# Gathering all four edge rounds with skipped rows and masked adds, in place of two masked rounds plus a zero-row gather and an accumulating gather

A Trainium2 kernel in raw Bass, reviewed for correctness before it was run.

## The reference

~~~python
import numpy as np
import jax
import jax.numpy as jnp
def _softmax(x, axis=-1):
    return jax.nn.softmax(x, axis=axis)
def _gelu(x):
    return jax.nn.gelu(x, approximate=True)
def _silu(x):
    return jax.nn.silu(x)
def _sigmoid(x):
    return jax.nn.sigmoid(x)
def _layernorm(x, axis=-1, eps=1e-05):
    m = jnp.mean(x, axis=axis, keepdims=True)
    v = jnp.var(x, axis=axis, keepdims=True)
    return (x - m) / jnp.sqrt(v + eps)
def _scatter_add(tgt, idx, src, axis=0):
    return tgt.at[idx].add(src)
def _segment_sum(src, seg, n):
    return jax.ops.segment_sum(src, seg, n)
kernel_name = 'mk_gnn_ffn_d1_gnn_r32_f92a8b'
def setup_inputs(seed: int=0):
    np.random.seed(seed)
    _w = jnp.asarray
    def _rec_inputs():
        import jax
        import jax.numpy as jnp
        _gk = jax.random.key(seed)
        x = -0.0003019 + 1 * jax.random.normal(jax.random.fold_in(_gk, 1), (10000, 1024), jnp.float32)
        src = jax.random.randint(jax.random.fold_in(_gk, 2), (5000,), 0, 10000, jnp.int32)
        dst = jnp.minimum((10000 * jax.random.uniform(jax.random.fold_in(_gk, 3), (5000,)) ** 2.0).astype(jnp.int32), 9999)
        _o = jnp.argsort(dst, stable=True)
        src = src[_o]
        dst = dst[_o]
        return (x, src, dst)
    x, src, dst = _rec_inputs()
    def _L0_gnn_setup():
        import jax, jax.numpy as jnp
        import numpy as np
        N = 625
        E = 10000
        D_IN = 1024
        D_OUT = 1024
        key = jax.random.key(seed)
        k1, k2, k3, k4 = jax.random.split(key, 4)
        x = jax.random.normal(k1, (N, D_IN), dtype=jnp.float32)
        edge_index = jax.random.randint(k2, (2, E), 0, N, dtype=jnp.int64)
        W = jax.random.normal(k3, (D_OUT, D_IN), dtype=jnp.float32) * (1.0 / np.sqrt(D_IN))
        b = jax.random.normal(k4, (D_OUT,), dtype=jnp.float32) * 0.01
        return {'x': x, 'edge_index': edge_index, 'W': W, 'b': b}
    _L0_gnn_all = _L0_gnn_setup()
    _L0_gnn_in = {k: v for k, v in _L0_gnn_all.items() if k in ('W', 'b')}
    del _L0_gnn_all
    def _L0_ffn_setup():
        import jax, jax.numpy as jnp
        import numpy as np
        B, S, D = (8, 128, 1024)
        E, R, K = (6, 16, 2)
        key = jax.random.key(seed)
        ks = jax.random.split(key, 9)
        sc = 0.02
        return {'x': jax.random.normal(ks[0], (B, S, D), jnp.float32), 'base_W': jax.random.normal(ks[1], (D, D), jnp.float32) * sc, 'base_b': jax.random.normal(ks[2], (D,), jnp.float32) * sc, 'shared_A': jax.random.normal(ks[3], (R, D), jnp.float32) * sc, 'shared_B': jax.random.normal(ks[4], (D, R), jnp.float32) * sc, 'routed_A': jax.random.normal(ks[5], (E, R, D), jnp.float32) * sc, 'routed_B': jax.random.normal(ks[6], (E, D, R), jnp.float32) * sc, 'router_W': jax.random.normal(ks[7], (E, D), jnp.float32) * sc, 'router_b': jax.random.normal(ks[8], (E,), jnp.float32) * sc}
    _L0_ffn_all = _L0_ffn_setup()
    _L0_ffn_in = {k: v for k, v in _L0_ffn_all.items() if k in ('base_W', 'base_b', 'shared_A', 'shared_B', 'routed_A', 'routed_B', 'router_W', 'router_b')}
    del _L0_ffn_all
    return {'x': x, 'src': src, 'dst': dst, 'L0_gnn_W': _L0_gnn_in['W'], 'L0_gnn_b': _L0_gnn_in['b'], 'L0_ffn_base_W': _L0_ffn_in['base_W'], 'L0_ffn_base_b': _L0_ffn_in['base_b'], 'L0_ffn_shared_A': _L0_ffn_in['shared_A'], 'L0_ffn_shared_B': _L0_ffn_in['shared_B'], 'L0_ffn_routed_A': _L0_ffn_in['routed_A'], 'L0_ffn_routed_B': _L0_ffn_in['routed_B'], 'L0_ffn_router_W': _L0_ffn_in['router_W'], 'L0_ffn_router_b': _L0_ffn_in['router_b']}
def reference(x, src, dst, L0_gnn_W, L0_gnn_b, L0_ffn_base_W, L0_ffn_base_b, L0_ffn_shared_A, L0_ffn_shared_B, L0_ffn_routed_A, L0_ffn_routed_B, L0_ffn_router_W, L0_ffn_router_b):
    import jax
    import jax.numpy as jnp
    def _L0_gnn_ref(x, edge_index, W, b):
        import jax, jax.numpy as jnp
        import numpy as np
        N = 625
        E = 10000
        D_IN = 1024
        D_OUT = 1024
        num_nodes = x.shape[0]
        self_idx = jnp.arange(num_nodes, dtype=edge_index.dtype)
        ei = jnp.concatenate([edge_index, jnp.stack([self_idx, self_idx], axis=0)], axis=1)
        row, col = (ei[0], ei[1])
        h = jnp.einsum('nd,od->no', x, W) + b
        deg = jnp.zeros((num_nodes,), dtype=h.dtype).at[row].add(1.0)
        deg_inv_sqrt = deg ** (-0.5)
        norm = deg_inv_sqrt[row] * deg_inv_sqrt[col]
        msg = norm[:, None] * h[col]
        out = jax.ops.segment_sum(msg, row, num_segments=num_nodes)
        return out
    def _L0_ffn_ref(x, base_W, base_b, shared_A, shared_B, routed_A, routed_B, router_W, router_b):
        import jax, jax.numpy as jnp
        import numpy as np
        B, S, D = (8, 128, 1024)
        E, R, K = (6, 16, 2)
        base_out = jax.lax.stop_gradient(jnp.einsum('bsi,oi->bso', x, base_W) + base_b)
        shared_out = jnp.einsum('bsr,or->bso', jnp.einsum('bsi,ri->bsr', x, shared_A), shared_B)
        logits = jnp.einsum('bsi,ei->bse', x, router_W) + router_b
        gate = jax.nn.softmax(logits, axis=-1)
        topk_w, topk_i = jax.lax.top_k(gate, K)
        sparse_w = jnp.sum(jax.nn.one_hot(topk_i, E, dtype=gate.dtype) * topk_w[..., None], axis=-2)
        sparse_w = sparse_w / (jnp.sum(sparse_w, axis=-1, keepdims=True) + 1e-06)
        h = jnp.einsum('bsi,eri->bser', x, routed_A)
        routed_outs = jnp.einsum('bser,eor->bseo', h, routed_B)
        routed_out = jnp.einsum('bseo,bse->bso', routed_outs, sparse_w)
        return base_out + shared_out + routed_out
    edge_index = jnp.stack([src, dst])
    x = x + _L0_gnn_ref(_layernorm(x, axis=-1), edge_index, L0_gnn_W, L0_gnn_b)
    x = x + _L0_ffn_ref(_layernorm(x, axis=-1)[None], L0_ffn_base_W, L0_ffn_base_b, L0_ffn_shared_A, L0_ffn_shared_B, L0_ffn_routed_A, L0_ffn_routed_B, L0_ffn_router_W, L0_ffn_router_b)[0]
    return x
_drawn_inputs = setup_inputs
def setup_inputs(seed=0):
    import zlib
    import numpy as np
    out = dict(_drawn_inputs(seed))
    spreads = {}
    factors = {'L0_gnn_b': 7.577,
     'L0_ffn_base_b': 4.218,
     'L0_ffn_router_W': 7.87,
     'L0_ffn_router_b': 200.0}
    for name, (base, spread) in spreads.items():
        noise = np.random.default_rng([zlib.crc32(name.encode()), seed]).standard_normal(out[name].shape)
        drawn = base * np.exp(spread * noise) if base else spread * noise
        out[name] = jnp.asarray(drawn.astype(out[name].dtype))
    for name, factor in factors.items():
        out[name] = (out[name] * factor).astype(out[name].dtype)
    return out
~~~

## The kernel before

This version passed the check below.

Parts that the change does not touch are left out, as marked.

~~~python
from contextlib import ExitStack
import concourse.bass as bass
from concourse import mybir
F32 = mybir.dt.float32
F32R = mybir.dt.float32r
BF16 = mybir.dt.bfloat16
I32 = mybir.dt.int32
U32 = mybir.dt.uint32
ALU = mybir.AluOpType
ACT = mybir.ActivationFunctionType
AX = mybir.AxisListType
P = 128
N = 10000
D = 1024
E = 5000
TILES = -(-N // P)
NPAD = TILES * P
CHUNKS = -(-E // P)
EPAD = CHUNKS * P
KB = D // P
HALF = 512
EXPERTS, RANK, TOPK = 6, 16, 2
ROUTED = RANK
LOGITS = RANK * (EXPERTS + 1)
HCOLS = LOGITS + EXPERTS
BCOLS = HCOLS + D
CUTS = [0, 380, 760, BCOLS]
KLOW = LOGITS + 1
LN_EPS = 1e-5
GATE_EPS = 1e-6
SPILLW = D + 1
FAR = 20000
ROUNDS, SKIPPED = 4, 2
LANE_SLOTS = TILES * ROUNDS
SLOTS = P * LANE_SLOTS
DEEP = 6
COMPARED = 16
RANK_AT, SCATTER_AT, BASE_AT = 4, 58, 68
class Chain:
    def __init__(self, sem):
        self.sem, self.at = sem, 0
    def link(self, eng, ins):
        self.at += 1
        ins.then_inc(self.sem, 1)
        eng.wait_ge(self.sem, self.at)
class LoopChain:
    def __init__(self, sem, per):
        self.sem, self.per, self.tile, self.at = sem, per, 0, 0
    def start(self, tile):
        self.tile, self.at = tile, 0
    def link(self, eng, ins):
        self.at += 1
        ins.then_inc(self.sem, 1)
        eng.wait_ge(self.sem, self.tile * self.per + self.at)
    def end(self):
        assert self.at == self.per, (self.at, self.per)
class Step:
    def __init__(self, k, q):
        self.k, self.q, self.i = k, q, DEEP * k + q
    def has(self, a):
        return not isinstance(self.i, int) or 0 <= self.i + a < TILES
    def tile(self, a):
        return self.i + a
    def mod(self, a, n):
        return (self.q + a) % n
    def uses(self, a, n):
        return self.k * (DEEP // n) + (self.q + a) // n + 1
def pipeline(eng, body, first, last, ahead):
# ... lines 69 to 90 left out
PIECES = rank_pieces()
RANK_PARTS = 1 + max(place for step in PIECES for _, _, _, place in step)
def gnn_ffn(nc, x, src, dst, w_t, b, base_t, b_low, router_b, out, deg_dram, spill_dram):
    h_dram = nc.dram_tensor("h_rows", (NPAD + P, D), F32).ap()
    r_dram = nc.dram_tensor("r_rows", (NPAD + P, D), F32).ap()
    slot_dram = nc.dram_tensor("slots", (SLOTS + EPAD, 1), I32).ap()
    with ExitStack() as ctx:
        def sem(name):
            return ctx.enter_context(nc.semaphore(name))
        def bank(name):
            return ctx.enter_context(nc.psum_tensor(name, [P, HALF], F32))
        base = -(-nc.sbuf_base // 64) * 64
        at = [base]
        size = {F32: 4, F32R: 4, I32: 4, U32: 4, BF16: 2}
        def place(name, shape, dt, offset=None):
            n = size[dt]
            for s in shape[1:]:
                n *= s
            here = at[0] if offset is None else offset
            if offset is None:
                at[0] += -(-n // 32) * 32
            return nc.alloc_sbuf_tensor_at(name, shape, dt, offset=here), here
        def sb(name, shape, dt, offset=None):
            return place(name, shape, dt, offset)[0]
        ident = sb("ident", [P, P], F32)
        rb_rows = sb("rb_rows", [P, EXPERTS], F32)
        before = sb("before", [P, EXPERTS, EXPERTS], F32)
        dis = sb("dis", [P, TILES], F32)
        dis2 = sb("dis2", [P, TILES], F32)
        sqd = sb("sqd", [P, TILES], F32)
        neg_half = sb("neg_half", [P, TILES], F32)
        offs = sb("offs", [P, TILES, ROUNDS], I32)
        taken = sb("taken", [P, TILES, SKIPPED], F32)
        row_now = [sb(f"row_now{q}", [P, ROUNDS], U32) for q in range(2)]
        tick = sb("tick", [P, 1], F32)
        tick_pool = sb("tick_pool", [P, 12], F32)
        tick_act = sb("tick_act", [P, 1], F32)
        spill_flag = sb("spill_flag", [1, 1], I32)
        spill_row = sb("spill_row", [P, CHUNKS], U32)
        spill_key = sb("spill_key", [P, CHUNKS], F32)
        lane = sb("lane", [P, 1], F32)
        st = sb("st", [P, 2, 6], F32)
# ... lines 133 to 197 left out
        xn = [sb(f"xn{q}", [P, D], F32) for q in range(5)]
        hrow = [sb(f"hrow{q}", [P, D], F32) for q in range(2)]
        b_rows = sb("b_rows", [P, D], F32)
        rows_end = at[0]
        at[0] = w_at
        acc = [sb(f"acc{q}", [P, D], F32) for q in range(DEEP)]
        z = [sb(f"z{q}", [P, D], F32) for q in range(2)]
        z_hi = [sb(f"z_hi{q}", [P, KB, P], F32R) for q in range(2)]
        z_lo = [sb(f"z_lo{q}", [P, KB, P], F32R) for q in range(2)]
        g = [[sb(f"g{q}{r}", [P, D], F32) for r in range(SKIPPED + 1)] for q in range(2)]
        here = at[0]
        at[0] = w_at + DEEP * 4 * D
        xg = sb("xg", [P, D], F32)
        ug = sb("ug", [P, D], F32)
        spill_diag, spill_ones, same, spill_low = (sb(n, [P, P], F32) for n in (
            "spill_diag", "spill_ones", "same", "spill_low"))
        key_now = sb("key_now", [P, 1], F32)
        earlier = sb("earlier", [P, 1], F32)
        target = sb("target", [P, 1], U32)
        assert at[0] <= w_end and here <= rows_end
        at[0] = rows_end
        slab = at[0] - base
        ctx.enter_context(nc.sbuf_tensor("slab", [P, slab // 4 + 16], F32))
        bt = [bank(f"bt{h}") for h in range(2)]
# ... lines 222 to 224 left out
        edges_in, edges_row_in, rows_in = sem("edges_in"), sem("edges_row_in"), sem("rows_in")
        w_in = [sem(f"w_in{k}") for k in range(KB)]
        base_in = [sem(f"base_in{k}") for k in range(KB)]
        bl_in = sem("bl_in")
        x_in = [sem(f"x_in{q}") for q in range(5)]
        h_stored = [sem(f"h_stored{q}") for q in range(2)]
        r_stored, zero_stored = sem("r_stored"), sem("zero_stored")
        slots_set, slots_put, slots_in = sem("slots_set"), sem("slots_put"), sem("slots_in")
        r_in = [sem(f"r_in{q}") for q in range(DEEP)]
        g_in = [[sem(f"g_in{q}{r}") for r in range(SKIPPED + 1)] for q in range(2)]
        g_full = [sem(f"g_full{q}") for q in range(2)]
        out_stored = [sem(f"out_stored{q}") for q in range(DEEP)]
        consts, zeroed, ident_ok, half_ok = (sem("consts"), sem("zeroed"), sem("ident_ok"),
                                             sem("half_ok"))
        w_hi_ok, w_lo_ok, rest_hi_ok, rest_lo_ok = (sem("w_hi_ok"), sem("w_lo_ok"),
                                                    sem("rest_hi_ok"), sem("rest_lo_ok"))
        ends_ok, ends_done = sem("ends_ok"), sem("ends_done")
        hot_ok, deg_done, deg_ok, dis_ok = (sem("hot_ok"), sem("deg_done"), sem("deg_ok"),
                                            sem("dis_ok"))
        edge_chain, rank_ok, slots_ok, tables_ok = (sem("edge_chain"), sem("rank_ok"),
# ... lines 245 to 252 left out
        row_copied, acc_stats_ok, acc_rstd_ok, acc_scales_ok = (
            sem("row_copied"), sem("acc_stats_ok"), sem("acc_rstd_ok"), sem("acc_scales_ok"))
        acc_chain, scale_chain = sem("acc_chain"), sem("scale_chain")
        z_ok, zt_done, z_hi_ok, z_lo_ok, h_done, logits_ok, exp_ok = (
            sem("z_ok"), sem("zt_done"), sem("z_hi_ok"), sem("z_lo_ok"), sem("h_done"),
# ... lines 258 to 269 left out
        def rows(t):
            return bass.ds(t * P, P)
        def part(q, v):
            a = HCOLS if v == 0 else 0
            return (bo[q][v][:, a:CUTS[v + 1] - CUTS[v]],
                    slice(CUTS[v] + a - HCOLS, CUTS[v + 1] - HCOLS))
        block = ctx.enter_context(nc.Block())
        @block.sync
        def _(sp):
# ... lines 279 to 290 left out
            load_x(2)
            for k in range(6, KB):
                load_w(k)
            load_x(3)
            sp.dma_start(b_rows[:], b.partition_broadcast(P)).then_inc(rows_in, 16)
            load_x(4)
            sp.dma_start(rb_rows[:], router_b.partition_broadcast(P)).then_inc(rows_in, 16)
            sp.dma_start(src_row_i[:], src.partition_broadcast(P)).then_inc(edges_row_in, 16)
            sp.dma_start(bl_raw[:], b_low).then_inc(bl_in, 16)
            sp.wait_ge(consts, 9)
            sp.dma_start(h_dram[NPAD:NPAD + P, :], zeros[:]).then_inc(zero_stored, 16)
            sp.dma_start(r_dram[NPAD:NPAD + P, :], zeros[:]).then_inc(zero_stored, 16)
            sp.dma_start(slot_dram[0:SLOTS, :].rearrange("(p s) a -> p (s a)", p=P),
                         offs[:].rearrange("p t r -> p (t r)")).then_inc(slots_set, 16)
            def store_rows(t):
                sp.wait_ge(h_ok, t + 1)
                sp.dma_start(h_dram[rows(t), :], hrow[t % 2][:]).then_inc(h_stored[t % 2], 16)
                sp.wait_ge(r_ok, t + 1)
                sp.dma_start(r_dram[rows(t), :], xn[t % 5][:]).then_inc(r_stored, 16)
# ... lines 310 to 312 left out
            for t in range(TILES + 1):
# ... lines 314 to 317 left out
                if t == BASE_AT - 1:
                    sp.wait_ge(slots_put, 16 * CHUNKS)
                    sp.dma_start(offs[:].rearrange("p t r -> p (t r)"),
                                 slot_dram[0:SLOTS, :].rearrange("(p s) a -> p (s a)", p=P)) \
                        .then_inc(slots_in, 16)
# ... lines 323 to 328 left out
            def step(s):
                if s.has(-1):
                    t = s.tile(-1)
# ... lines 332 to 334 left out
                if s.has(5):
                    a = s.mod(5, DEEP)
                    if s.has(-1):
                        sp.wait_ge(out_stored[a], 16 * (s.uses(5, DEEP) - 1))
                    sp.dma_start(acc[a][:], r_dram[rows(s.tile(5)), :]).then_inc(r_in[a], 16)
            sp.wait_ge(rows_ready, 1)
            pipeline(sp, step, -5, TILES, 5)
            for q in range(DEEP):
                sp.wait_ge(out_stored[q], 16 * ((TILES - 1 - q) // DEEP + 1))
            sp.wait_ge(slots_set, 16)
            sp.wait_ge(slots_in, 16)
        @block.gpsimd
        def _(pool):
            def carry_wait(n):
                nc.gpsimd.tensor_tensor(tick_pool[:, n:n + 1], neg_half[:, 0:1],
                                        neg_half[:, 0:1], ALU.mult)
            nc.gpsimd.memset(neg_half[:], -0.5).then_inc(half_ok, 1)
            nc.gpsimd.memset(ident[:], 0.0).then_inc(zeroed, 1)
            pool.wait_ge(zeroed, 1)
            nc.gpsimd.affine_select(out=ident[:], in_=ident[:], compare_op=ALU.not_equal, fill=1.0,
                                    base=0, pattern=[[-1, P]], channel_multiplier=1) \
                .then_inc(ident_ok, 1)
            nc.gpsimd.iota(iota_i[:], pattern=[[1, P]], base=0, channel_multiplier=0) \
                .then_inc(consts, 1)
            nc.gpsimd.iota(lane_i[:], pattern=[[0, 1]], base=0, channel_multiplier=1) \
                .then_inc(consts, 1)
            nc.gpsimd.iota(dump_i[:], pattern=[[P, CHUNKS]], base=SLOTS, channel_multiplier=1) \
                .then_inc(consts, 1)
            nc.gpsimd.iota(offs[:, :, 0:SKIPPED], pattern=[[0, TILES], [0, SKIPPED]], base=FAR,
                           channel_multiplier=0).then_inc(consts, 1)
            nc.gpsimd.iota(offs[:, :, SKIPPED:ROUNDS],
                           pattern=[[0, TILES], [0, ROUNDS - SKIPPED]], base=NPAD,
                           channel_multiplier=1).then_inc(consts, 1)
            nc.gpsimd.memset(zeros[:], 0.0).then_inc(consts, 1)
            nc.gpsimd.memset(hs[:], 1.0).then_inc(consts, 1)
            nc.gpsimd.memset(before[:], 1.0).then_inc(consts, 1)
            nc.gpsimd.memset(rank_parts[:], 0.0).then_inc(consts, 1)
            def rstd(t):
                pool.wait_ge(stats_ok, t + 1)
                nc.gpsimd.tensor_tensor(pw[:], pin[:], neg_half[:, 0:1], ALU.pow) \
                    .then_inc(rstd_ok, 1)
            pool.wait_ge(half_ok, 1)
            rstd(0)
            nc.gpsimd.memset(earlier_of[:], 1.0).then_inc(consts, 1)
            pool.wait_ge(consts, 10)
            rstd(1)
            nc.gpsimd.affine_select(out=earlier_of[:, CHUNKS, :], in_=earlier_of[:, CHUNKS, :],
                                    compare_op=ALU.is_gt, fill=0.0, base=0, pattern=[[-1, P]],
                                    channel_multiplier=1).then_inc(consts, 1)
            nc.gpsimd.affine_select(out=before[:], in_=before[:], compare_op=ALU.is_gt, fill=0.0,
                                    base=0, pattern=[[1, EXPERTS], [-1, EXPERTS]],
                                    channel_multiplier=0).then_inc(consts, 1)
            for t in range(TILES):
                if t == 2:
                    pool.wait_ge(deg_ok, 1)
                    nc.gpsimd.tensor_tensor(dis[:, 0:4], deg[:, 0:4], neg_half[:, 0:4], ALU.pow) \
                        .then_inc(dis_ok, 1)
# ... lines 392 to 396 left out
                if SCATTER_AT <= t < SCATTER_AT + CHUNKS // 5:
                    if t == SCATTER_AT:
                        pool.wait_ge(slots_set, 16)
                        pool.wait_ge(slots_ok, 1)
                        carry_wait(0)
                    for c in range(5 * (t - SCATTER_AT), 5 * (t - SCATTER_AT) + 5):
                        nc.gpsimd.indirect_dma_start(
                            slot_dram, bass.IndirectOffsetOnAxis(ap=slot_u[:, c:c + 1], axis=0),
                            dst_i[:, c:c + 1], None, bounds_check=SLOTS + EPAD - 1,
                            oob_is_err=True).then_inc(slots_put, 16)
            for q in range(2):
                pool.wait_ge(h_stored[q], 16 * ((TILES - 1 - q) // 2 + 1))
            pool.wait_ge(r_stored, 16 * TILES)
            pool.wait_ge(zero_stored, 32)
            pool.wait_ge(slots_in, 16)
            pool.wait_ge(tables_ok, 1)
            spills = pool.value_load(spill_flag[0:1, 0:1], min_val=0, max_val=1)
            with pool.If(spills > 0):
                nc.gpsimd.memset(spill_low[:], 1.0).then_inc(spill_zeroed, 1)
                nc.gpsimd.memset(xg[:], 0.0).then_inc(spill_zeroed, 1)
                pool.wait_ge(spill_zeroed, 2)
                nc.gpsimd.affine_select(out=spill_low[:], in_=spill_low[:], compare_op=ALU.is_gt,
                                        fill=0.0, base=0, pattern=[[-1, P]],
                                        channel_multiplier=1).then_inc(spill_low_ok, 1)
                nc.gpsimd.memset(spill_ones[:], 1.0).then_inc(spill_low_ok, 1)
                with pool.Fori(0, CHUNKS) as c:
                    nc.gpsimd.tensor_copy(row_now[0][:, 0:1], spill_row[:, bass.ds(c, 1)]) \
                        .then_inc(spill_copied, 1)
                    pool.wait_ge(spill_copied, c + 1)
                    carry_wait(1)
                    nc.gpsimd.indirect_dma_start(
                        xg[:], None, h_dram,
                        bass.IndirectOffsetOnAxis(ap=row_now[0][:, 0:1], axis=0),
                        bounds_check=NPAD - 1, oob_is_err=False).then_inc(spill_in, 16)
                    pool.wait_ge(spill_sum_ok, 2 * (c + 1))
                    carry_wait(2)
                    nc.gpsimd.indirect_dma_start(
                        r_dram, bass.IndirectOffsetOnAxis(ap=target[:, 0:1], axis=0), ug[:],
                        None, bounds_check=NPAD + P - 1, oob_is_err=True, compute_op=ALU.add) \
                        .then_inc(spill_added, 16)
                    pool.wait_ge(spill_added, 16 * (c + 1))
            carry_wait(3)
            pool.sem_inc(rows_ready, 1)
            def step(s):
                if s.has(3):
                    q = s.mod(3, 2)
                    pool.wait_ge(g_in[q][SKIPPED], 16 * s.uses(3, 2))
                    carry_wait(4 + 4 * (s.q % 2))
                    nc.gpsimd.indirect_dma_start(
                        g[q][SKIPPED][:], None, h_dram,
                        bass.IndirectOffsetOnAxis(ap=row_now[q][:, ROUNDS - 1:ROUNDS], axis=0),
                        bounds_check=NPAD + P - 1, oob_is_err=True, compute_op=ALU.add) \
                        .then_inc(g_full[q], 16)
                if s.has(2):
                    pool.wait_ge(acc_stats_ok, s.tile(2) + 1)
                    nc.gpsimd.tensor_tensor(pw[:], pin[:], neg_half[:, 0:1], ALU.pow) \
                        .then_inc(acc_rstd_ok, 1)
                if s.has(4):
                    t = s.tile(4)
                    q = s.mod(4, 2)
                    nc.gpsimd.tensor_copy(row_now[q][:], offs[:, bass.ds(t, 1), :]) \
                        .then_inc(row_copied, 1)
                    pool.wait_ge(row_copied, t + 1)
                    carry_wait(5 + 4 * (s.q % 2))
                    for r in (SKIPPED, 0, 1):
                        skips = r < SKIPPED
                        nc.gpsimd.indirect_dma_start(
                            g[q][r][:], None, h_dram,
                            bass.IndirectOffsetOnAxis(ap=row_now[q][:, r:r + 1], axis=0),
                            bounds_check=(NPAD if skips else NPAD + P) - 1,
                            oob_is_err=not skips).then_inc(g_in[q][r], 16)
            pipeline(pool, step, -4, TILES - 3, 5)
        @block.scalar
        def _(act):
            def normalise(t):
                act.wait_ge(x_in[t % 5], 16 * (t // 5 + 1))
                act.wait_ge(scales_ok, t + 1)
                if t >= 2:
                    act.wait_ge(ut_done, 2 * (t - 1))
                nc.scalar.activation(un[t % 2][:], xn[t % 5][:], ACT.Identity, bias=shift[:],
# ... lines 477 to 530 left out
            def step(s):
                if s.has(2):
                    n = s.tile(2)
# ... lines 534 to 538 left out
                if s.has(0):
                    act.wait_ge(logits_ok, s.tile(0) + 1)
                    nc.scalar.activation(ex[:], lg[:], ACT.Exp, accum_out=ex_sum[:]) \
                        .then_inc(exp_ok, 1)
                if s.has(1):
                    n = s.tile(1)
                    for h in range(2):
                        act.wait_ge(zt_done, 2 * n + h + 1)
                        if h == 0 and s.has(-1):
                            act.wait_ge(second_done, 3 * s.tile(0))
# ... lines 549 to 551 left out
                if s.has(0):
                    act.wait_ge(hst_done, s.tile(0) + 1)
# ... lines 554 to 557 left out
        def _(pe):
# ... lines 559 to 626 left out
            with pe.If(spills > 0):
                pe.wait_ge(spill_low_ok, 2)
                with pe.Fori(0, CHUNKS) as c:
                    pe.wait_ge(spill_diag_ok, c + 1)
                    nc.tensor.matmul(six[0][:, 0:P], spill_ones[:], spill_diag[:], start=True,
                                     stop=True).then_inc(spill_keys_done, 1)
                    pe.wait_ge(spill_in, 16 * (c + 1))
                    pe.wait_ge(spill_same_ok, c + 1)
# ... lines 635 to 645 left out
            def step(s):
                if s.has(0):
                    p = s.tile(0)
# ... lines 649 to 653 left out
                    if s.has(-2):
                        pe.wait_ge(out_ok, 3 * s.tile(-1))
                    second(s, 0, range(KB)).then_inc(h_done, 1)
                if s.has(1):
                    pe.wait_ge(z_ok, s.tile(1) + 1)
                    if s.has(-1):
                        pe.wait_ge(hs_lo_ok, s.tile(0))
                    transposes(z[s.mod(1, 2)], zt_done)
                if s.has(0):
                    p = s.tile(0)
# ... lines 664 to 667 left out
                    if s.has(1):
                        pe.wait_ge(z_lo_ok, 2 * s.tile(1) + 1)
# ... lines 670 to 673 left out
                    for v in range(3):
# ... lines 675 to 679 left out
                        nc.tensor.matmul(ps, hs_lo[:], bl_hi[:, cols], start=False, stop=True,
                                         skip_group_check=True).then_inc(second_done, 1)
            pipeline(pe, step, -1, TILES - 1, 5)
        @block.vector
        def _(dve):
# ... lines 685 to 715 left out
            def finish_rows(t):
# ... lines 717 to 725 left out
                nc.vector.scalar_tensor_tensor(hrow[t % 2][:], b_rows[:], dis[:, t:t + 1],
                                               hrow[t % 2][:], ALU.mult, ALU.add).then_inc(h_ok, 1)
                dve.wait_ge(h_ok, t + 1)
                nc.vector.scalar_tensor_tensor(xn[t % 5][:], xn[t % 5][:], sqd[:, t:t + 1],
                                               hrow[t % 2][:], ALU.mult, ALU.add).then_inc(r_ok, 1)
            def degrees():
                dve.wait_ge(ends_done, 1)
                nc.vector.tensor_copy(src_i[:], six[5][:, 0:CHUNKS])
                link(nc.vector.tensor_copy(dst_i[:], six[5][:, P:P + CHUNKS]))
                nc.vector.memset(tick[:], 0.0).then_inc(hot_ok, 1)
                dve.wait_ge(consts, 11)
                for v, (op, by) in enumerate([(ALU.logical_shift_right, 7),
                                              (ALU.bitwise_and, P - 1)]):
                    link(nc.vector.tensor_scalar(parts_i[:, v, :], src_i[:], by, None, op))
                link(nc.vector.tensor_copy(parts[:], parts_i[:]))
                link(nc.vector.tensor_copy(iota[:], iota_i[:]))
                nc.vector.tensor_tensor(
                    hot_tile[:], parts[:, 0, :].unsqueeze(2).to_broadcast([P, CHUNKS, TILES]),
                    iota[:, 0:TILES].unsqueeze(1).to_broadcast([P, CHUNKS, TILES]),
                    ALU.is_equal).then_inc(hot_ok, 1)
                nc.vector.tensor_tensor(
                    hot_local[:], parts[:, 1, :].unsqueeze(2).to_broadcast([P, CHUNKS, P]),
                    iota[:].unsqueeze(1).to_broadcast([P, CHUNKS, P]),
                    ALU.is_equal).then_inc(hot_ok, 1)
            def columns():
# ... lines 751 to 764 left out
            def slot_table():
# ... lines 766 to 777 left out
                link(nc.vector.tensor_tensor(slot[:], slot[:], real[:], ALU.mult))
                nc.vector.tensor_tensor(slot_u[:], slot[:], dump[:], ALU.add).then_inc(slots_ok, 1)
                nc.vector.tensor_reduce(over_max[:], over[:], AX.X, ALU.max).then_inc(max_ok, 1)
                link(nc.vector.tensor_scalar(srcs[:], srcs[:], lane[:], 1.0, ALU.add, ALU.add))
# ... lines 782 to 799 left out
            for t in range(TILES + 1):
# ... lines 801 to 806 left out
                if t == 2:
                    dve.wait_ge(deg_done, 1)
                    nc.vector.tensor_scalar(deg[:], bt[0][:, 0:TILES], 1.0, None, ALU.add) \
                        .then_inc(deg_ok, 1)
                    dve.wait_ge(deg_ok, 1)
                    link(nc.vector.reciprocal(dis2[:], deg[:]))
                if t + 1 < TILES:
                    low_rows(t + 1)
                if t == 2:
                    statistics(4)
                if t + 2 < TILES:
                    scales(t + 2)
                if t == 2:
                    finish_rows(0)
                    finish_rows(1)
                if t == RANK_AT - 1:
                    dve.wait_ge(consts, 12)
                    columns()
                if RANK_AT <= t < RANK_AT + len(PIECES):
                    compare(PIECES[t - RANK_AT])
                if t == SCATTER_AT - 1:
                    slot_table()
                if t == SCATTER_AT:
                    dve.wait_ge(max_done, 1)
                    link(nc.vector.tensor_reduce(over_max[0:1, :], bt[0][0:1, 0:P], AX.X, ALU.max))
                    nc.vector.tensor_copy(spill_flag[:], over_max[0:1, :]).then_inc(tables_ok, 1)
                if t == BASE_AT:
                    dve.wait_ge(slots_in, 16)
                    link(nc.vector.tensor_scalar(taken[:], offs[:, :, 0:SKIPPED], float(NPAD), None,
                                                 ALU.is_lt))
                if t == BASE_AT - 4:
                    dve.wait_ge(rest_hi_ok, 1)
                    nc.vector.tensor_tensor(bl_lo[:], bl_raw[:], bl_hi[:].bitcast(F32),
                                            ALU.subtract).then_inc(rest_lo_ok, 1)
                if BASE_AT + 2 <= t < BASE_AT + 2 + KB:
                    k = t - BASE_AT - 2
                    dve.wait_ge(rest_hi_ok, k + 2)
                    nc.vector.tensor_tensor(base_lo[:, k, :], base_raw[:, k, :],
# ... lines 845 to 847 left out
            with dve.If(spills > 0):
                spill = LoopChain(spill_chain, 3)
                pick = LoopChain(spill_pick, 5)
                dve.wait_ge(spill_low_ok, 2)
                with dve.Fori(0, CHUNKS) as c:
                    spill.start(c)
                    spill.link(dve, nc.vector.tensor_copy(key_now[:], spill_key[:, bass.ds(c, 1)]))
                    nc.vector.tensor_scalar(spill_diag[:], ident[:], key_now[:], None, ALU.mult) \
                        .then_inc(spill_diag_ok, 1)
                    dve.wait_ge(spill_keys_done, c + 1)
                    nc.vector.tensor_scalar(same[:], six[0][:, 0:P], key_now[:], None,
                                            ALU.is_equal).then_inc(spill_same_ok, 1)
                    dve.wait_ge(spill_same_ok, c + 1)
                    spill.link(dve, nc.vector.tensor_tensor(spill_diag[:], same[:], spill_low[:],
                                                            ALU.mult))
                    spill.link(dve, nc.vector.tensor_reduce(earlier[:], spill_diag[:], AX.X,
                                                            ALU.add))
                    spill.end()
                    pick.start(c)
                    pick.link(dve, nc.vector.tensor_scalar(earlier[:], earlier[:], 0.5, None,
                                                           ALU.is_lt))
                    pick.link(dve, nc.vector.scalar_tensor_tensor(
                        earlier[:], key_now[:], 0.0, earlier[:], ALU.is_ge, ALU.mult))
                    pick.link(dve, nc.vector.tensor_scalar(key_now[:], key_now[:], lane[:],
                                                           float(NPAD), ALU.subtract,
                                                           ALU.subtract))
                    pick.link(dve, nc.vector.tensor_tensor(key_now[:], key_now[:], earlier[:],
                                                           ALU.mult))
                    dve.wait_ge(spill_in, 16 * (c + 1))
                    nc.vector.tensor_scalar(target[:], key_now[:], lane[:], float(NPAD), ALU.add,
                                            ALU.add).then_inc(spill_sum_ok, 1)
                    dve.wait_ge(spill_sum_done, c + 1)
                    for h in range(2):
                        ins = nc.vector.tensor_copy(ug[:, h * HALF:(h + 1) * HALF], bt[h][:])
                    pick.link(dve, ins)
                    pick.end()
                    nc.vector.memset(tick[:], 0.0).then_inc(spill_sum_ok, 1)
            accs = LoopChain(acc_chain, 6)
            scale_c = LoopChain(scale_chain, 1)
            route = LoopChain(route_chain, 12)
            def add_skipping(s):
                n = s.tile(3)
                q = s.mod(3, 2)
                a = acc[s.mod(3, DEEP)]
                accs.start(n)
                dve.wait_ge(r_in[s.mod(3, DEEP)], 16 * s.uses(3, DEEP))
                for r in range(SKIPPED):
                    dve.wait_ge(g_in[q][r], 16 * s.uses(3, 2))
                    accs.link(dve, nc.vector.scalar_tensor_tensor(
                        a[:], g[q][r][:], taken[:, bass.ds(n, 1), r], a[:], ALU.mult, ALU.add))
            def acc_statistics(s):
                n = s.tile(3)
                q = s.mod(3, 2)
                a = acc[s.mod(3, DEEP)]
                dve.wait_ge(g_full[q], 16 * s.uses(3, 2))
                accs.link(dve, nc.vector.tensor_tensor(a[:], a[:], g[q][SKIPPED][:], ALU.add))
                for h in range(2):
                    accs.link(dve, nc.vector.bn_stats(st[:, h, :], a[:, h * HALF:(h + 1) * HALF]))
                nc.vector.memset(tick[:], 0.0)
                accs.link(dve, nc.vector.bn_aggr(mv[:], st[:].rearrange("p a b -> p (a b)")))
                nc.vector.tensor_scalar(pin[:], mv[:, 1:2], dis2[:, bass.ds(n, 1)], LN_EPS,
                                        ALU.mult, ALU.add).then_inc(acc_stats_ok, 1)
                accs.end()
            def acc_scales(s):
                n = s.tile(2)
                scale_c.start(n)
                dve.wait_ge(acc_rstd_ok, n + 1)
                if s.has(1):
                    dve.wait_ge(z_ok, n)
                scale_c.link(dve, nc.vector.tensor_tensor(scale[:], pw[:], dis[:, bass.ds(n, 1)],
                                                          ALU.mult))
                nc.vector.scalar_tensor_tensor(shift[:], mv[:, 0:1], -1.0, scale[:], ALU.mult,
                                               ALU.mult).then_inc(acc_scales_ok, 1)
                scale_c.end()
            def finish(s):
                t = s.tile(-1)
                for v in range(3):
                    ps, cols = part(s.mod(-1, 2), v)
                    dve.wait_ge(second_done, 3 * t + v + 1)
                    av = acc[s.mod(-1, DEEP)][:, cols]
                    nc.vector.scalar_tensor_tensor(av, av, dis[:, bass.ds(t, 1)], ps, ALU.mult,
                                                   ALU.add).then_inc(out_ok, 1)
            def choose(s):
                p = s.tile(0)
                bh = bo[s.mod(0, 2)][0]
                route.start(p)
                dve.wait_ge(h_done, p + 1)
# ... lines 935 to 948 left out
                route.link(dve, nc.vector.tensor_tensor(above[:], above[:], tied[:], ALU.add))
                route.link(dve, nc.vector.tensor_reduce(place_of[:], above[:], AX.X, ALU.add))
                route.link(dve, nc.vector.scalar_tensor_tensor(
                    wt[:], place_of[:], float(TOPK), gate[:], ALU.is_lt, ALU.mult,
                    accum_out=wt_sum[:]))
                route.link(dve, nc.vector.tensor_scalar(wt_sum[:], wt_sum[:], GATE_EPS, None,
                                                        ALU.add))
                route.link(dve, nc.vector.reciprocal(wt_sum[:], wt_sum[:]))
                route.end()
                nc.vector.tensor_scalar(wt[:], wt[:], wt_sum[:], None, ALU.mult) \
                    .then_inc(route_last, 1)
                nc.vector.tensor_copy(hs[:, 0:ROUTED], bh[:, 0:ROUTED])
# ... lines 961 to 966 left out
            def low_parts(s):
                for h in range(2):
                    dve.wait_ge(z_hi_ok, 2 * s.tile(1) + h + 1)
                    nc.vector.tensor_tensor(z_lo[s.mod(1, 2)][:, 4 * h:4 * h + 4, :],
                                            bt[h][:].rearrange("p (k n) -> p k n", n=P),
                                            z_hi[s.mod(1, 2)][:, 4 * h:4 * h + 4, :].bitcast(F32),
                                            ALU.subtract).then_inc(z_lo_ok, 1)
            def step(s):
                if s.has(-1):
                    finish(s)
                if s.has(2):
                    acc_scales(s)
                if s.has(3):
                    add_skipping(s)
                if s.has(0):
                    choose(s)
                if s.has(1):
                    low_parts(s)
                if s.has(3):
                    acc_statistics(s)
                if s.has(0):
                    p = s.tile(0)
                    dve.wait_ge(hs_hi_ok, p + 1)
# ... lines 990 to 992 left out
def kernel(x, src, dst, L0_gnn_W, L0_gnn_b, L0_ffn_base_W, L0_ffn_base_b, L0_ffn_shared_A,
# ... lines 994 to 1002 left out
    arrays = {
        "x": padded(a(x), NPAD, 0),
        "src": padded(a(src), EPAD, NPAD),
        "dst": padded(a(dst), EPAD, 0),
        "w_t": np.ascontiguousarray(a(L0_gnn_W).T),
# ... lines 1008 to 1017 left out
    aps = [nc.dram_tensor(n, v.shape, mybir.dt.from_np(v.dtype), kind="ExternalInput").ap()
           for n, v in arrays.items()]
    out = nc.dram_tensor("out", (NPAD, D), F32, kind="ExternalOutput").ap()
    deg = nc.dram_tensor("deg", (NPAD, 1), F32).ap()
    spill = nc.dram_tensor("spill", (NPAD + P, SPILLW), F32).ap()
# ... lines 1023 to 1026 left out
~~~

## The change

Each node row takes up to four edge rows from `h_rows`. The change treats all four rounds alike: empty slots hold `FAR`, the indirect gather skips them by its bounds check, and the Vector engine multiplies each gathered tile by a 0/1 entry of `taken` while adding it into `acc`. This removes the accumulating gather, its wait on the GpSimd queue and the reads of zero rows for empty slots. The cost is one more `g` tile per parity and one more Vector add per tile.

~~~diff
--- before.py
+++ after.py
@@ -29,9 +29,9 @@
 LN_EPS = 1e-5
 GATE_EPS = 1e-6
 SPILLW = D + 1
 FAR = 20000
-ROUNDS, SKIPPED = 4, 2
+ROUNDS = 4
 LANE_SLOTS = TILES * ROUNDS
 SLOTS = P * LANE_SLOTS
 DEEP = 6
 COMPARED = 16
@@ -119,9 +119,9 @@
         dis2 = sb("dis2", [P, TILES], F32)
         sqd = sb("sqd", [P, TILES], F32)
         neg_half = sb("neg_half", [P, TILES], F32)
         offs = sb("offs", [P, TILES, ROUNDS], I32)
-        taken = sb("taken", [P, TILES, SKIPPED], F32)
+        taken = sb("taken", [P, TILES, ROUNDS], F32)
         row_now = [sb(f"row_now{q}", [P, ROUNDS], U32) for q in range(2)]
         tick = sb("tick", [P, 1], F32)
         tick_pool = sb("tick_pool", [P, 12], F32)
         tick_act = sb("tick_act", [P, 1], F32)
@@ -203,9 +203,9 @@
         acc = [sb(f"acc{q}", [P, D], F32) for q in range(DEEP)]
         z = [sb(f"z{q}", [P, D], F32) for q in range(2)]
         z_hi = [sb(f"z_hi{q}", [P, KB, P], F32R) for q in range(2)]
         z_lo = [sb(f"z_lo{q}", [P, KB, P], F32R) for q in range(2)]
-        g = [[sb(f"g{q}{r}", [P, D], F32) for r in range(SKIPPED + 1)] for q in range(2)]
+        g = [[sb(f"g{q}{r}", [P, D], F32) for r in range(ROUNDS)] for q in range(2)]
         here = at[0]
         at[0] = w_at + DEEP * 4 * D
         xg = sb("xg", [P, D], F32)
         ug = sb("ug", [P, D], F32)
@@ -230,10 +230,9 @@
         h_stored = [sem(f"h_stored{q}") for q in range(2)]
         r_stored, zero_stored = sem("r_stored"), sem("zero_stored")
         slots_set, slots_put, slots_in = sem("slots_set"), sem("slots_put"), sem("slots_in")
         r_in = [sem(f"r_in{q}") for q in range(DEEP)]
-        g_in = [[sem(f"g_in{q}{r}") for r in range(SKIPPED + 1)] for q in range(2)]
-        g_full = [sem(f"g_full{q}") for q in range(2)]
+        g_in = [[sem(f"g_in{q}{r}") for r in range(ROUNDS)] for q in range(2)]
         out_stored = [sem(f"out_stored{q}") for q in range(DEEP)]
         consts, zeroed, ident_ok, half_ok = (sem("consts"), sem("zeroed"), sem("ident_ok"),
                                              sem("half_ok"))
         w_hi_ok, w_lo_ok, rest_hi_ok, rest_lo_ok = (sem("w_hi_ok"), sem("w_lo_ok"),
@@ -296,9 +295,9 @@
             load_x(4)
             sp.dma_start(rb_rows[:], router_b.partition_broadcast(P)).then_inc(rows_in, 16)
             sp.dma_start(src_row_i[:], src.partition_broadcast(P)).then_inc(edges_row_in, 16)
             sp.dma_start(bl_raw[:], b_low).then_inc(bl_in, 16)
-            sp.wait_ge(consts, 9)
+            sp.wait_ge(consts, 8)
             sp.dma_start(h_dram[NPAD:NPAD + P, :], zeros[:]).then_inc(zero_stored, 16)
             sp.dma_start(r_dram[NPAD:NPAD + P, :], zeros[:]).then_inc(zero_stored, 16)
             sp.dma_start(slot_dram[0:SLOTS, :].rearrange("(p s) a -> p (s a)", p=P),
                          offs[:].rearrange("p t r -> p (t r)")).then_inc(slots_set, 16)
@@ -359,25 +358,22 @@
             nc.gpsimd.iota(lane_i[:], pattern=[[0, 1]], base=0, channel_multiplier=1) \
                 .then_inc(consts, 1)
             nc.gpsimd.iota(dump_i[:], pattern=[[P, CHUNKS]], base=SLOTS, channel_multiplier=1) \
                 .then_inc(consts, 1)
-            nc.gpsimd.iota(offs[:, :, 0:SKIPPED], pattern=[[0, TILES], [0, SKIPPED]], base=FAR,
+            nc.gpsimd.iota(offs[:], pattern=[[0, TILES], [0, ROUNDS]], base=FAR,
                            channel_multiplier=0).then_inc(consts, 1)
-            nc.gpsimd.iota(offs[:, :, SKIPPED:ROUNDS],
-                           pattern=[[0, TILES], [0, ROUNDS - SKIPPED]], base=NPAD,
-                           channel_multiplier=1).then_inc(consts, 1)
+            nc.gpsimd.memset(before[:], 1.0).then_inc(consts, 1)
             nc.gpsimd.memset(zeros[:], 0.0).then_inc(consts, 1)
             nc.gpsimd.memset(hs[:], 1.0).then_inc(consts, 1)
-            nc.gpsimd.memset(before[:], 1.0).then_inc(consts, 1)
             nc.gpsimd.memset(rank_parts[:], 0.0).then_inc(consts, 1)
             def rstd(t):
                 pool.wait_ge(stats_ok, t + 1)
                 nc.gpsimd.tensor_tensor(pw[:], pin[:], neg_half[:, 0:1], ALU.pow) \
                     .then_inc(rstd_ok, 1)
             pool.wait_ge(half_ok, 1)
             rstd(0)
             nc.gpsimd.memset(earlier_of[:], 1.0).then_inc(consts, 1)
-            pool.wait_ge(consts, 10)
+            pool.wait_ge(consts, 9)
             rstd(1)
             nc.gpsimd.affine_select(out=earlier_of[:, CHUNKS, :], in_=earlier_of[:, CHUNKS, :],
                                     compare_op=ALU.is_gt, fill=0.0, base=0, pattern=[[-1, P]],
                                     channel_multiplier=1).then_inc(consts, 1)
@@ -437,17 +433,8 @@
                     pool.wait_ge(spill_added, 16 * (c + 1))
             carry_wait(3)
             pool.sem_inc(rows_ready, 1)
             def step(s):
-                if s.has(3):
-                    q = s.mod(3, 2)
-                    pool.wait_ge(g_in[q][SKIPPED], 16 * s.uses(3, 2))
-                    carry_wait(4 + 4 * (s.q % 2))
-                    nc.gpsimd.indirect_dma_start(
-                        g[q][SKIPPED][:], None, h_dram,
-                        bass.IndirectOffsetOnAxis(ap=row_now[q][:, ROUNDS - 1:ROUNDS], axis=0),
-                        bounds_check=NPAD + P - 1, oob_is_err=True, compute_op=ALU.add) \
-                        .then_inc(g_full[q], 16)
                 if s.has(2):
                     pool.wait_ge(acc_stats_ok, s.tile(2) + 1)
                     nc.gpsimd.tensor_tensor(pw[:], pin[:], neg_half[:, 0:1], ALU.pow) \
                         .then_inc(acc_rstd_ok, 1)
@@ -457,15 +444,13 @@
                     nc.gpsimd.tensor_copy(row_now[q][:], offs[:, bass.ds(t, 1), :]) \
                         .then_inc(row_copied, 1)
                     pool.wait_ge(row_copied, t + 1)
                     carry_wait(5 + 4 * (s.q % 2))
-                    for r in (SKIPPED, 0, 1):
-                        skips = r < SKIPPED
+                    for r in range(ROUNDS):
                         nc.gpsimd.indirect_dma_start(
                             g[q][r][:], None, h_dram,
                             bass.IndirectOffsetOnAxis(ap=row_now[q][:, r:r + 1], axis=0),
-                            bounds_check=(NPAD if skips else NPAD + P) - 1,
-                            oob_is_err=not skips).then_inc(g_in[q][r], 16)
+                            bounds_check=NPAD - 1, oob_is_err=False).then_inc(g_in[q][r], 16)
             pipeline(pool, step, -4, TILES - 3, 5)
         @block.scalar
         def _(act):
             def normalise(t):
@@ -732,9 +717,9 @@
                 dve.wait_ge(ends_done, 1)
                 nc.vector.tensor_copy(src_i[:], six[5][:, 0:CHUNKS])
                 link(nc.vector.tensor_copy(dst_i[:], six[5][:, P:P + CHUNKS]))
                 nc.vector.memset(tick[:], 0.0).then_inc(hot_ok, 1)
-                dve.wait_ge(consts, 11)
+                dve.wait_ge(consts, 10)
                 for v, (op, by) in enumerate([(ALU.logical_shift_right, 7),
                                               (ALU.bitwise_and, P - 1)]):
                     link(nc.vector.tensor_scalar(parts_i[:, v, :], src_i[:], by, None, op))
                 link(nc.vector.tensor_copy(parts[:], parts_i[:]))
@@ -819,9 +804,9 @@
                 if t == 2:
                     finish_rows(0)
                     finish_rows(1)
                 if t == RANK_AT - 1:
-                    dve.wait_ge(consts, 12)
+                    dve.wait_ge(consts, 11)
                     columns()
                 if RANK_AT <= t < RANK_AT + len(PIECES):
                     compare(PIECES[t - RANK_AT])
                 if t == SCATTER_AT - 1:
@@ -831,9 +816,9 @@
                     link(nc.vector.tensor_reduce(over_max[0:1, :], bt[0][0:1, 0:P], AX.X, ALU.max))
                     nc.vector.tensor_copy(spill_flag[:], over_max[0:1, :]).then_inc(tables_ok, 1)
                 if t == BASE_AT:
                     dve.wait_ge(slots_in, 16)
-                    link(nc.vector.tensor_scalar(taken[:], offs[:, :, 0:SKIPPED], float(NPAD), None,
+                    link(nc.vector.tensor_scalar(taken[:], offs[:], float(NPAD), None,
                                                  ALU.is_lt))
                 if t == BASE_AT - 4:
                     dve.wait_ge(rest_hi_ok, 1)
                     nc.vector.tensor_tensor(bl_lo[:], bl_raw[:], bl_hi[:].bitcast(F32),
@@ -881,27 +866,27 @@
                         ins = nc.vector.tensor_copy(ug[:, h * HALF:(h + 1) * HALF], bt[h][:])
                     pick.link(dve, ins)
                     pick.end()
                     nc.vector.memset(tick[:], 0.0).then_inc(spill_sum_ok, 1)
-            accs = LoopChain(acc_chain, 6)
+            accs = LoopChain(acc_chain, 7)
             scale_c = LoopChain(scale_chain, 1)
             route = LoopChain(route_chain, 12)
-            def add_skipping(s):
+            def add_rows(s, rounds):
                 n = s.tile(3)
                 q = s.mod(3, 2)
                 a = acc[s.mod(3, DEEP)]
-                accs.start(n)
-                dve.wait_ge(r_in[s.mod(3, DEEP)], 16 * s.uses(3, DEEP))
-                for r in range(SKIPPED):
+                for r in rounds:
                     dve.wait_ge(g_in[q][r], 16 * s.uses(3, 2))
                     accs.link(dve, nc.vector.scalar_tensor_tensor(
                         a[:], g[q][r][:], taken[:, bass.ds(n, 1), r], a[:], ALU.mult, ALU.add))
+            def first_edges(s):
+                accs.start(s.tile(3))
+                dve.wait_ge(r_in[s.mod(3, DEEP)], 16 * s.uses(3, DEEP))
+                add_rows(s, range(2))
             def acc_statistics(s):
                 n = s.tile(3)
-                q = s.mod(3, 2)
                 a = acc[s.mod(3, DEEP)]
-                dve.wait_ge(g_full[q], 16 * s.uses(3, 2))
-                accs.link(dve, nc.vector.tensor_tensor(a[:], a[:], g[q][SKIPPED][:], ALU.add))
+                add_rows(s, range(2, ROUNDS))
                 for h in range(2):
                     accs.link(dve, nc.vector.bn_stats(st[:, h, :], a[:, h * HALF:(h + 1) * HALF]))
                 nc.vector.memset(tick[:], 0.0)
                 accs.link(dve, nc.vector.bn_aggr(mv[:], st[:].rearrange("p a b -> p (a b)")))
@@ -976,9 +961,9 @@
                     finish(s)
                 if s.has(2):
                     acc_scales(s)
                 if s.has(3):
-                    add_skipping(s)
+                    first_edges(s)
                 if s.has(0):
                     choose(s)
                 if s.has(1):
                     low_parts(s)
~~~

## The check

The check is the build for the chip, then a run in the instruction-level simulator with its race detector on. The run must end, and the outputs must be finite and agree with the reference within bounds. The ways it can end:

A. it passes
B. a data race: two accesses to the same memory (SBUF, PSUM or DRAM) that nothing orders, a PSUM bank conflict among them
C. a semaphore race: a wait that different increments can meet, or an increment or clear that is not ordered with a wait and can change what the wait sees
D. deadlock or hang: instructions wait on each other for ever, whether the build finds the cycle, the simulator stops, or the run times out
E. NaN or inf turns up in an output or on the way
F. wrong values: finite, but they differ from the reference by more than the check allows
G. a read of memory that was never written or still holds another tile's data, or an access out of bounds
H. the build refuses the kernel: no space, an operand or instruction that the hardware rules do not allow, or a check of the builder such as low-precision accumulation
I. the chip stops the program with an error

## The review, before the run

**Reuse of `g` and `row_now`.** This is the first risk, because the GpSimd wait on `g_in[q][SKIPPED]` is gone.
- At GpSimd step i the gathers for tile i+4 overwrite `g[q][*]` and `row_now[q]`, last used by tile i+2.
- Before that, the same step runs `pool.wait_ge(acc_stats_ok, s.tile(2) + 1)`, which is i+3. It is met only when `acc_statistics` of tile i+2 has ended.
- By then the Vector engine has waited on all four `g_in[q][r]` and on every linked add. The old DMAs have landed and their data has been read.
- Tiles 0 and 1 have no predecessor. Tile 2 waits for the statistics of tile 0. Ordered.

**Gather counts.** Each `g_in[q][r]` gets 16 per use and is awaited at `16 * s.uses(3, 2)`. A parity's next DMA starts only after the previous one was awaited, so no two DMAs in flight share a semaphore.

**Deadlock.** The Vector engine at step i needs tile i+3's gathers, issued at GpSimd step i-1. That step waits for tile i+1's statistics, made at Vector step i-2. There is no cycle.

**Chain length.** There are two adds in `first_edges`, two in `acc_statistics`, two `bn_stats` and one `bn_aggr`. That makes 7, matching `LoopChain(acc_chain, 7)`.

**`consts`.**
- The new order is iota_i 1, lane_i 2, dump_i 3, offs 4, before 5, zeros 6, hs 7, rank_parts 8, earlier_of 9, its select 10, before's select 11.
- The waits 8, 9, 10 and 11 cover what 9, 10, 11 and 12 covered.
- The SP wait still ends before `rstd(0)`. zeros and hs keep their numbers.
- An unseen wait at 12 could hang.

**Indices and masks.** `FAR` = 20000 exceeds `NPAD` = 10112, so an empty slot is out of bounds for `NPAD - 1` and gives 0 in `taken`. Real columns are at most 9999. `taken` is `[P, TILES, ROUNDS]`, the shape of `offs[:]`, and is computed after `slots_in`. About 80% of round-3 gathers skip every row. The completion increment should still arrive, as with any skipped row.

**Stale data in `g`.** This decides E. A skipped row is read and multiplied by zero, so NaN there would survive.
- The tiles now span `w_at` + 48 KiB to + 80 KiB; they ended at 72 KiB.
- Newly exposed to unfilled reads are 56–60 and 68–80 KiB.
- The overlay runs from the weights through `xn`, `hrow` and `b_rows`. Two 32 KiB weight halves plus the row buffers would cover this range with finite data.
- The old skipping tiles lay at 48–56 and 60–68 KiB of the same overlay and passed.

**Overlay ordering.** GpSimd waits for every `h_stored`, for `r_stored` at `16 * TILES`, for `zero_stored` and for `slots_in` before any gather. PE and ACT uses of the row buffers precede `h_ok` and `r_ok`.

**Space.**
- `g` grows by 8 KiB inside the overlay. Its end, 80 KiB, should satisfy `here <= rows_end`: 64 KiB of weights plus 32 KiB of `xn`, `hrow` and `b_rows` gives at least 96 KiB.
- `taken` grows outside it, from 640 to 1280 padded bytes.
- The Trainium skill (SBUF page) gives about 208 KiB usable per partition. Two base halves of 35.7 KiB, the weights and the row buffers come near that, so 640 bytes could matter.
- The semaphore count is unchanged: two more `g_in`, two fewer `g_full`.

**Numerics.** Four sequential fp32 adds replace an add of a pre-summed pair. The difference is rounding only.

**Least trusted place.** The SBUF budget and what lies under `g[1][2]` and `g[1][3]` at first use, because that layout is not shown.

Chances: A 76%, B 4%, C 1%, D 3%, E 4%, F 2%, G 3%, H 6%, I 1%.

Forecast: A

## The result

The version passed the check. It also gave the right result on a Trainium2 chip.

## An earlier try

An earlier version of this change deadlocked:

~~~text
DeadlockException: Deadlock detected!
simulate(): machine quiescent with 11 timeline(s) still parked — deadlock:
  core 0 I-10096: parked on SemWait { wait: SyncWait { sync_type: semaphore, id: 173, ant_name: Some("rstd_ok"), wait_mode: sem_ge_imm, wait_value: Some(2), wait_reg: None }, receive_overhead_ns: 11 }
  core 0 I-1635: parked on SemWait { wait: SyncWait { sync_type: semaphore, id: 174, ant_name: Some("scales_ok"), wait_mode: sem_ge_imm, wait_value: Some(2), wait_reg: None }, receive_overhead_ns: 8 }
  core 0 I-1637: parked on DeviceAcquire { device: Engine { engine: Activation, component: WAIT_STAGE }, role: OTHER, parts: DeviceParts { mask: 65535, mode: 0 } }
  core 0 I-1639: parked on DeviceAcquire { device: Engine { engine: Activation, component: WAIT_STAGE }, role: OTHER, parts: DeviceParts { mask: 65535, mode: 0 } }
  core 0 I-1641: parked on DeviceAcquire { device: Engine { engine: Activation, component: WAIT_STAGE }, role: OTHER, parts: DeviceParts { mask: 65535, mode: 0 } }
  core 0 I-1643: parked on DeviceAcquire { device: Engine { engine: Activation, component: WAIT_STAGE }, role: OTHER, parts: DeviceParts { mask: 65535, mode: 0 } }
[cut]
~~~

From that version to this one:

~~~diff
--- before.py
+++ after.py
@@ -290,19 +290,19 @@
             load_x(2)
             for k in range(6, KB):
                 load_w(k)
             load_x(3)
             sp.dma_start(b_rows[:], b.partition_broadcast(P)).then_inc(rows_in, 16)
             load_x(4)
             sp.dma_start(rb_rows[:], router_b.partition_broadcast(P)).then_inc(rows_in, 16)
             sp.dma_start(src_row_i[:], src.partition_broadcast(P)).then_inc(edges_row_in, 16)
             sp.dma_start(bl_raw[:], b_low).then_inc(bl_in, 16)
-            sp.wait_ge(consts, 9)
+            sp.wait_ge(consts, 8)
             sp.dma_start(h_dram[NPAD:NPAD + P, :], zeros[:]).then_inc(zero_stored, 16)
             sp.dma_start(r_dram[NPAD:NPAD + P, :], zeros[:]).then_inc(zero_stored, 16)
             sp.dma_start(slot_dram[0:SLOTS, :].rearrange("(p s) a -> p (s a)", p=P),
                          offs[:].rearrange("p t r -> p (t r)")).then_inc(slots_set, 16)
             def store_rows(t):
                 sp.wait_ge(h_ok, t + 1)
                 sp.dma_start(h_dram[rows(t), :], hrow[t % 2][:]).then_inc(h_stored[t % 2], 16)
                 sp.wait_ge(r_ok, t + 1)
                 sp.dma_start(r_dram[rows(t), :], xn[t % 5][:]).then_inc(r_stored, 16)
@@ -366,19 +366,19 @@
             nc.gpsimd.memset(hs[:], 1.0).then_inc(consts, 1)
             nc.gpsimd.memset(rank_parts[:], 0.0).then_inc(consts, 1)
             def rstd(t):
                 pool.wait_ge(stats_ok, t + 1)
                 nc.gpsimd.tensor_tensor(pw[:], pin[:], neg_half[:, 0:1], ALU.pow) \
                     .then_inc(rstd_ok, 1)
             pool.wait_ge(half_ok, 1)
             rstd(0)
             nc.gpsimd.memset(earlier_of[:], 1.0).then_inc(consts, 1)
-            pool.wait_ge(consts, 10)
+            pool.wait_ge(consts, 9)
             rstd(1)
             nc.gpsimd.affine_select(out=earlier_of[:, CHUNKS, :], in_=earlier_of[:, CHUNKS, :],
                                     compare_op=ALU.is_gt, fill=0.0, base=0, pattern=[[-1, P]],
                                     channel_multiplier=1).then_inc(consts, 1)
             nc.gpsimd.affine_select(out=before[:], in_=before[:], compare_op=ALU.is_gt, fill=0.0,
                                     base=0, pattern=[[1, EXPERTS], [-1, EXPERTS]],
                                     channel_multiplier=0).then_inc(consts, 1)
             for t in range(TILES):
                 if t == 2:
@@ -712,19 +712,19 @@
                                                hrow[t % 2][:], ALU.mult, ALU.add).then_inc(h_ok, 1)
                 dve.wait_ge(h_ok, t + 1)
                 nc.vector.scalar_tensor_tensor(xn[t % 5][:], xn[t % 5][:], sqd[:, t:t + 1],
                                                hrow[t % 2][:], ALU.mult, ALU.add).then_inc(r_ok, 1)
             def degrees():
                 dve.wait_ge(ends_done, 1)
                 nc.vector.tensor_copy(src_i[:], six[5][:, 0:CHUNKS])
                 link(nc.vector.tensor_copy(dst_i[:], six[5][:, P:P + CHUNKS]))
                 nc.vector.memset(tick[:], 0.0).then_inc(hot_ok, 1)
-                dve.wait_ge(consts, 11)
+                dve.wait_ge(consts, 10)
                 for v, (op, by) in enumerate([(ALU.logical_shift_right, 7),
                                               (ALU.bitwise_and, P - 1)]):
                     link(nc.vector.tensor_scalar(parts_i[:, v, :], src_i[:], by, None, op))
                 link(nc.vector.tensor_copy(parts[:], parts_i[:]))
                 link(nc.vector.tensor_copy(iota[:], iota_i[:]))
                 nc.vector.tensor_tensor(
                     hot_tile[:], parts[:, 0, :].unsqueeze(2).to_broadcast([P, CHUNKS, TILES]),
                     iota[:, 0:TILES].unsqueeze(1).to_broadcast([P, CHUNKS, TILES]),
                     ALU.is_equal).then_inc(hot_ok, 1)
@@ -799,19 +799,19 @@
                     low_rows(t + 1)
                 if t == 2:
                     statistics(4)
                 if t + 2 < TILES:
                     scales(t + 2)
                 if t == 2:
                     finish_rows(0)
                     finish_rows(1)
                 if t == RANK_AT - 1:
-                    dve.wait_ge(consts, 12)
+                    dve.wait_ge(consts, 11)
                     columns()
                 if RANK_AT <= t < RANK_AT + len(PIECES):
                     compare(PIECES[t - RANK_AT])
                 if t == SCATTER_AT - 1:
                     slot_table()
                 if t == SCATTER_AT:
                     dve.wait_ge(max_done, 1)
                     link(nc.vector.tensor_reduce(over_max[0:1, :], bt[0][0:1, 0:P], AX.X, ALU.max))
                     nc.vector.tensor_copy(spill_flag[:], over_max[0:1, :]).then_inc(tables_ok, 1)
~~~

## Why

**The constants count.** The earlier try decides this place. It already had the single `offs` iota, and the printed difference to this version is four wait numbers.

The printed GpSimd increments of `consts` are now: `iota_i`, `lane_i`, `dump_i`, `offs`, `before`, `zeros`, `hs` and `rank_parts`, making 8. After `rstd(0)`, the memset of `earlier_of` makes 9. In the earlier try the next line was `pool.wait_ge(consts, 10)`. The tenth increment is the `affine_select` on `earlier_of`, which stands after that wait and after `rstd(1)` in the same queue. GpSimd therefore waited for an instruction behind its own wait.

The report agrees. One instruction is parked on `rstd_ok` at 2, the increment `rstd(1)` would give. Another is parked on `scales_ok` at 2, which matches `act.wait_ge(scales_ok, t + 1)` for t = 1. The `consts` wait itself is not in the uncut text, so that link comes from the count.

With 8, 9, 10 and 11, each wait covers the same work as before. Had only the 10 been lowered, the Vector wait at 12 would have met a total of 11 and hung (not run).

**Reuse of `g` and `row_now`.** GpSimd step i gathers tile i+4 into the buffers of tile i+2. Earlier in that step stands `pool.wait_ge(acc_stats_ok, s.tile(2) + 1)`, which asks for the statistics of tile i+2. Those follow four waits on `g_in[q][r]` and four linked adds. The same wait stood there before the change. The removed wait on `g_in[q][SKIPPED]` ordered the accumulating gather behind the plain gather into the same tile, and that need went away with the accumulating gather. Issuing the `has(4)` block ahead of the `has(2)` block would let a gather write under those adds (not run).

**No cycle in the pipeline.** Of its waits on GpSimd, Vector step i meets first the one in `acc_scales`, for the power of GpSimd step i. That power waits for the statistics of Vector step i-1. Its `first_edges` then needs gathers issued at GpSimd step i-1, which lie earlier still.

**Chain length.** Two adds, two adds, two `bn_stats` and one `bn_aggr` make 7, as `LoopChain(acc_chain, 7)` says. Leaving 6 would fail `assert self.at == self.per`, since `acc_statistics` ends with `accs.end()` (not run).

**Mask and skip agree.** Empty slots hold 20000. `bounds_check=NPAD - 1` skips them, and `ALU.is_lt` against `float(NPAD)` gives 0. Every in-range row is both fetched and counted. If rounds 2 and 3 had kept `NPAD + lane` under the new bound with `oob_is_err=False`, they would be skipped as well, so the two tests share one threshold.

**Skipped rows are still read.** A zero factor does not remove NaN, so the bytes under all eight `g` tiles must be finite. The tiles lie 48 to 80 KiB past `w_at`. The simulator fills unwritten memory with NaN, and the outputs were finite and right, so the skipped rows that were read held finite data. Which buffers left it there is in omitted lines.

**What stays open.** The passing run shows that the layout fits but not by how much. Nothing shown says whether the spill branch ran.

## On a chip

The version gave the right result on a Trainium2 chip, so the waits and the skipped gathers worked there at least in that run. The NaN fill belongs to the simulator, so a right chip result alone does not prove that the bytes under skipped rows were written by this kernel; the simulator pass supports that better. One chip run does not show every timing; against late gathers the code rests on full counts, 16 per use of each `g_in[q][r]`, with no two gathers in flight on one semaphore, and the Trainium skill's DMA page says that only the full 16 means all data has landed.

## The review in hindsight

The forecast was right. Two steps decided it. The first was the recount of `consts` to 11 with the waits at 8, 9, 10 and 11; the earlier try hung exactly where that count had not been carried into the waits. The second was finding that `pool.wait_ge(acc_stats_ok, s.tile(2) + 1)` guards the reuse of `g` and `row_now`, with the step numbers worked out; that line is unchanged from the version before.

The review also saw that skipped rows are read and that zero times NaN survives, and located the newly exposed ranges correctly at 56–60 and 68–80 KiB.

Its argument on space is weaker: "64 KiB of weights plus 32 KiB of `xn`, `hrow` and `b_rows`" is partly an estimate about buffers in omitted lines. The review marked the layout as not shown and kept chances on E, G and H, so the estimate did no harm.

## What to carry to other kernels

When a change removes or adds an instruction that increments a shared counting semaphore, list all its increments in order and recompute every wait on every engine. A wait in the same queue as its increments hangs if its number is reached only by an instruction behind it. When a wait is deleted along with the work it served, find which remaining line now orders the reuse of those buffers. When gathers skip rows and a zero mask hides them, check that the memory under the skipped rows is finite at first use.
